# A change to a kernel

A Trainium2 kernel in Tile for eight cores. Each change is traced through the code before it is run; then its result is given, and at the end why.

## The inputs

From the reference program:

~~~python
kernel_name = 'mk_seq_preln_d1_jaxref_r8_8f780b'
~~~

The reference program's inputs, by name, type and shape, before any split over the cores:

~~~text
L0_attn_x: bfloat16 [4, 1024, 128]
L0_attn_ln_w: bfloat16 [128]
L0_attn_ln_b: bfloat16 [128]
L0_attn_wq: bfloat16 [16, 128, 8]
L0_attn_wk: bfloat16 [16, 128, 8]
L0_attn_wv: bfloat16 [16, 128, 8]
L0_attn_wo: bfloat16 [128, 128]
L0_ffn_rw: bfloat16 [8, 128]
L0_ffn_rb: bfloat16 [8]
L0_ffn_w1: bfloat16 [8, 128, 512]
L0_ffn_b1: bfloat16 [8, 512]
L0_ffn_w2: bfloat16 [8, 512, 128]
L0_ffn_b2: bfloat16 [8, 128]
L0_ffn_sw1: bfloat16 [128, 512]
L0_ffn_sb1: bfloat16 [512]
L0_ffn_sw2: bfloat16 [512, 128]
L0_ffn_sb2: bfloat16 [128]
~~~

## The kernel

This version passes the check below.

~~~python
from concourse import mybir, bass
F32 = mybir.dt.float32
BF = mybir.dt.bfloat16
H16 = mybir.dt.float16
U32 = mybir.dt.uint32
I32 = mybir.dt.int32
ACT = mybir.ActivationFunctionType
ALU = mybir.AluOpType
AX = mybir.AxisListType
ET = mybir.EngineType
EPS = 1e-5
CAP = 512.0
SC = 1.0 / (8.0 ** 0.5)
SLO, SHI = 1e-30, 1e30
PAY = 68
def input_shard_spec():
    return {"L0_attn_x": (("core_a", "core_b"), None, None)}
def kernel(tc, ins, outs):
    nc = tc.nc
    pid = nc.partition_id()
    par = pid % 2
    V, G, PE, S = nc.vector, nc.gpsimd, nc.tensor, nc.scalar
    with tc.tile_pool(name="sb", bufs=1) as sb, \
            tc.tile_pool(name="wk", bufs=2) as wk, \
            tc.tile_pool(name="pp", bufs=8) as ppool, \
            tc.tile_pool(name="ps", bufs=1, space=bass.MemoryType.PSUM) as ps:
        xd = ins["L0_attn_x"]
        x_k = sb.tile([128, 8, 128], BF, name="x_k")
        x_o = sb.tile([128, 4, 128], BF, name="x_o")
        x_rows = xd[0]
        x_par = x_rows.rearrange("(t p two) d -> two p t d", two=2, p=128)
        x_blk = x_rows.rearrange("(k p) d -> p k d", p=128)
        nc.sync.dma_start(out=x_k[:, 0:2], in_=x_blk[:, 0:2])
        nc.scalar.dma_start(out=x_k[:, 2:4], in_=x_blk[:, 2:4])
        lnwb = sb.tile([128, 2], BF, name="lnwb")
        nc.sync.dma_start(out=lnwb[:, 0:1], in_=ins["L0_attn_ln_w"][:].rearrange("(p o) -> p o", o=1))
        nc.sync.dma_start(out=lnwb[:, 1:2], in_=ins["L0_attn_ln_b"][:].rearrange("(p o) -> p o", o=1))
        wraw = {}
        for nm, eng in (("q", nc.scalar), ("k", nc.sync), ("v", nc.sync)):
            w = sb.tile([128, 16, 8], BF, name="wraw_" + nm)
            eng.dma_start(out=w[:], in_=ins["L0_attn_w" + nm][:].rearrange("h d e -> d h e"))
            wraw[nm] = w[:].rearrange("p h e -> p (h e)")
        nc.sync.dma_start(out=x_k[:, 4:8], in_=x_blk[:, 4:8])
        nc.sync.dma_start(out=x_o[:], in_=x_par[bass.ds(par, 1)].rearrange("o p t d -> p (o t) d"))
        wo_raw = sb.tile([128, 128], BF, name="wo_raw")
        nc.sync.dma_start(out=wo_raw[:], in_=ins["L0_attn_wo"][:])
        rw_raw = sb.tile([8, 128], BF, name="rw_raw")
        nc.sync.dma_start(out=rw_raw[:], in_=ins["L0_ffn_rw"][:])
        rb_bc = sb.tile([128, 8], BF, name="rb_bc")
        nc.sync.dma_start(out=rb_bc[:], in_=ins["L0_ffn_rb"][:].rearrange("(o e) -> o e", o=1).broadcast_to([128, 8]))
        w1r = sb.tile([128, 9, 512], BF, name="w1r")
        w1l = sb.tile([128, 9, 512], BF, name="w1l")
        b1r = sb.tile([9, 512], BF, name="b1r")
        w2r = sb.tile([128, 9, 4, 128], BF, name="w2r")
        b2blk = sb.tile([128, 4, 128], BF, name="b2blk")
        nc.sync.dma_start(out=w1r[:, 0:8, :], in_=ins["L0_ffn_w1"][:].rearrange("e d f -> d e f"))
        nc.sync.dma_start(out=w1l[:, 0:8, :], in_=ins["L0_ffn_w1"][:, 127:128, :].rearrange("e o f -> o e f").broadcast_to([128, 8, 512]))
        nc.sync.dma_start(out=w1r[:, 8, :], in_=ins["L0_ffn_sw1"][:])
        nc.sync.dma_start(out=w1l[:, 8, :], in_=ins["L0_ffn_sw1"][127:128, :].broadcast_to([128, 512]))
        nc.sync.dma_start(out=b1r[0:8, :], in_=ins["L0_ffn_b1"][:])
        nc.sync.dma_start(out=b1r[8:9, :], in_=ins["L0_ffn_sb1"][:].rearrange("(o f) -> o f", o=1))
        nc.sync.dma_start(out=w2r[:, 0:8], in_=ins["L0_ffn_w2"][:].rearrange("e (c p) d -> p e c d", c=4))
        nc.sync.dma_start(out=w2r[:, 8], in_=ins["L0_ffn_sw2"][:].rearrange("(c p) d -> p c d", c=4))
        G.memset(b2blk[:], 0.0)
        for t in range(4):
            nc.sync.dma_start(out=b2blk[32 * t:32 * t + 8, t, :], in_=ins["L0_ffn_b2"][:])
            nc.sync.dma_start(out=b2blk[32 * t + 8:32 * t + 9, t, :], in_=ins["L0_ffn_sb2"][:].rearrange("(o f) -> o f", o=1))
        mhalf = sb.tile([128, 4], F32, name="mhalf")
        epsb = sb.tile([128, 1], F32, name="epsb")
        sd = sb.tile([128, 2], F32, name="sd")
        dmy = sb.tile([128, 1], F32, name="dmy")
        jmp = sb.tile([128, 128], F32, name="jmp")
        bi = sb.tile([128, 16], F32, name="bi")
        mi = sb.tile([128, 64], F32, name="mi")
        iota8 = sb.tile([128, 8], F32, name="iota8")
        id16 = sb.tile([128, 128], H16, name="id16")
        bml = sb.tile([128, 16], F32, name="bml")
        bm = sb.tile([128, 16], H16, name="bm")
        BM = sb.tile([128, 16, 128], H16, name="BM")
        ln_wb = sb.tile([128, 2], F32, name="ln_wb")
        cm2 = sb.tile([128, 2, 64], BF, name="cm2")
        zz = sb.tile([128, 512], BF, name="zz")
        VA = sb.tile([128, 8, 16, 10], H16, name="VA")
        pz = [sb.tile([128, 16, 128], BF, name="pz%d" % i) for i in range(2)]
        m127 = sb.tile([128, 2], F32, name="m127")
        id32 = sb.tile([128, 128], F32, name="id32")
        strict_m1 = sb.tile([128, 128], BF, name="strict_m1")
        incl_m1 = sb.tile([128, 128], BF, name="incl_m1")
        Mp = sb.tile([128, 4, 32], BF, name="Mp")
        onesb = sb.tile([128, 128], BF, name="onesb")
        smask = sb.tile([128, 8, 16], BF, name="smask")
        idb = sb.tile([128, 128], BF, name="idb")
        cmask = sb.tile([128, 64], BF, name="cmask")
        def consts_a():
            G.iota(bi[:], pattern=[[-8, 16]], base=0, channel_multiplier=1, allow_small_or_imprecise_dtypes=True)
            G.iota(jmp[:], pattern=[[1, 128]], base=0, channel_multiplier=-1, allow_small_or_imprecise_dtypes=True)
            G.iota(mi[:], pattern=[[2, 64]], base=0, channel_multiplier=-1, allow_small_or_imprecise_dtypes=True)
            G.iota(iota8[:], pattern=[[1, 8]], base=0, channel_multiplier=0, allow_small_or_imprecise_dtypes=True)
            V.memset(zz[:], 0.0)
            V.memset(mhalf[:], -0.5)
            V.memset(epsb[:], EPS * EPS / (1.0 + EPS))
            V.memset(VA[:, :, :, 8:9], 1.0)
            V.tensor_single_scalar(bml[:], bi[:], 7.0, op=ALU.is_le)
            V.scalar_tensor_tensor(bm[:], bi[:], 0.0, bml[:], ALU.is_ge, ALU.mult)
            V.tensor_single_scalar(id16[:], jmp[:], 0.0, op=ALU.is_equal)
            V.tensor_copy(BM[:, 0:8], bm[:, 0:8].unsqueeze(2).broadcast_to([128, 8, 128]))
            G.tensor_copy(BM[:, 8:16], bm[:, 8:16].unsqueeze(2).broadcast_to([128, 8, 128]))
        def consts_b():
            V.tensor_single_scalar(cm2[:, 0, :], mi[:], 0.0, op=ALU.is_ge)
            V.tensor_single_scalar(cm2[:, 1, :], mi[:], -1.0, op=ALU.is_ge)
            V.tensor_copy(cmask[:], cm2[:, bass.ds(par, 1), :].rearrange("p o f -> p (o f)"))
            V.tensor_copy(idb[:], id16[:])
        def consts_e():
            V.tensor_single_scalar(m127[:, 1:2], jmp[:, 0:1], -126.5, op=ALU.is_le)
            V.tensor_single_scalar(m127[:, 0:1], jmp[:, 0:1], -126.5, op=ALU.is_ge)
            V.tensor_single_scalar(id32[:], jmp[:], 0.0, op=ALU.is_equal)
        def consts_f():
            G.tensor_scalar(strict_m1[:], jmp[:], 0.0, 1.0, ALU.is_gt, ALU.subtract)
            G.tensor_scalar(incl_m1[:], jmp[:], 0.0, 1.0, ALU.is_ge, ALU.subtract)
            G.memset(onesb[:], 1.0)
            G.memset(Mp[:], 0.0)
            G.memset(smask[:], 1.0)
            G.memset(smask[:, :, 0:1], 0.0)
        KT = sb.tile([128, 1024], H16, name="KT")
        QBD = sb.tile([128, 4, 16, 128], H16, name="QBD")
        zx = sb.tile([128, 4, 128], F32, name="zx")
        x1 = sb.tile([128, 4, 128], F32, name="x1")
        uT = sb.tile([128, 512], H16, name="uT")
        mine = sb.tile([128, PAY], BF, name="mine")
        rwT = sb.tile([128, 8], F32, name="rwT")
        w1c = sb.tile([128, 9, 4, 128], H16, name="w1c")
        prepd = {}
        def go(f, *a):
            for _ in f(*a) or ():
                pass
        def prep_lnA(t, agg=True):
            st = wk.tile([128, 2, 6], F32, name="st")
            mv = wk.tile([128, 2, 2], F32, name="mv")
            for i in range(2):
                V.bn_stats(st[:, i, :], x_k[:, 2 * t + i, :])
            prepd[t] = (st, mv)
            if agg:
                prep_lnA2(t)
        def prep_lnA2(t):
            st, mv = prepd[t]
            for i in range(2):
                V.bn_aggr(mv[:, i, :], st[:, i, :])
            rs = wk.tile([128, 2], F32, name="rs")
            prepd[t] = (mv, rs)
            if t > 1:
                prep_eps(t)
        def prep_eps(t):
            mv = prepd[t][0]
            V.tensor_single_scalar(mv[:, :, 1], mv[:, :, 1], EPS * EPS / (1.0 + EPS), op=ALU.add)
        def prep_sd(t):
            mv, rs = prepd[t]
            S.activation(sd[:], mv[:, :, 1], ACT.Sqrt, bias=epsb[:])
        def prep_rs(t):
            V.reciprocal(prepd[t][1][:], sd[:])
        def prep_pow(t):
            mv, rs = prepd[t]
            G.tensor_tensor(rs[:], mv[:, :, 1], mhalf[:, 0:2], ALU.pow)
        yns = {}
        def prep_lnB(t, eng=None, ii=(0, 1)):
            eng = eng or (V if t < 2 else G)
            mv, rs = prepd[t]
            if 0 in ii:
                yns[t] = wk.tile([128, 2, 128], H16, name="yn")
            for i in ii:
                eng.tensor_scalar(yns[t][:, i], x_k[:, 2 * t + i, :], mv[:, i, 0:1], rs[:, i:i + 1], ALU.subtract, ALU.mult)
        def prep_trP(t, tag="misc"):
            yn = yns.pop(t)
            tp = ps.tile([128, 2, 128], H16, name="tp", tag="misc") if tag == "misc" else \
                ps.tile([128, 2, 512], F32, name="sc", tag="sc", bufs=3)[:, 0, 0:128].bitcast(H16).rearrange("p (a b) -> p a b", a=2)
            for i in range(2):
                PE.transpose(tp[:, i, :], yn[:, i], id16[:])
            prepd[t] = tp
        def prep_trV(t):
            tp = prepd[t]
            yT = wk.tile([128, 2, 128], H16, name="yT")
            V.tensor_scalar(yT[:], tp[:], ln_wb[:, 0:1], ln_wb[:, 1:2], ALU.mult, ALU.add)
            prepd[t] = yT
        def prep_tr(t):
            prep_trP(t)
            yield
            prep_trV(t)
        def prep_q(t):
            prep_qP(t)
            yield
            prep_qV(t)
        def prep_qP(t):
            qp = ps.tile([128, 256], F32, name="qp", tag="misc")
            PE.matmul(qp[:], lhsT=wraw["q"], rhs=prepd[t][:].rearrange("p a b -> p (a b)"), start=True, stop=True)
            qts[t] = qp
        def prep_qV(t):
            qp = qts[t]
            QT = wk.tile([128, 128], H16, name="QT")
            V.tensor_copy(QT[:], qp[:].rearrange("p (i two) -> p two i", two=2)[:, bass.ds(par, 1), :].rearrange("p o i -> p (o i)"))
            qts[t] = QT
        def prep_k(t):
            kp = ps.tile([128, 256], F32, name="kp", tag="acc" if t == 0 else "misc")
            PE.matmul(kp[:], lhsT=wraw["k"], rhs=prepd[t][:].rearrange("p a b -> p (a b)"), start=True, stop=True)
            yield
            (S.copy if t == 0 else V.tensor_copy)(KT[:, t * 256:(t + 1) * 256], kp[:])
        qts = {}
        def qbd(t, h0, h1, eng=V):
            eng.tensor_tensor(QBD[:, t, h0:h1, :], qts[t][:].unsqueeze(1).broadcast_to([128, h1 - h0, 128]), BM[:, h0:h1, :], ALU.mult)
        def prep_v(t):
            yT = prepd[t]
            vp = ps.tile([128, 2, 128], F32, name="vp", tag="acc" if t == 0 else "misc")
            for j in range(2):
                PE.matmul(vp[:, j, :], lhsT=yT[:, j, :], rhs=wraw["v"], start=True, stop=True)
            yield
            V.tensor_copy(VA[:, 2 * t:2 * t + 2, :, 0:8], vp[:].rearrange("p j (h e) -> p j h e", e=8))
        ownd = {}
        def own_st(t):
            st = wk.tile([128, 2, 6], F32, name="st4")
            mv = sb.tile([128, 2, 2], F32, name="mv4_%d" % t)
            for i in range(2):
                V.bn_stats(st[:, i, :], x_o[:, t + i, :])
            for i in range(2):
                V.bn_aggr(mv[:, i, :], st[:, i, :])
            V.tensor_single_scalar(mv[:, :, 1], mv[:, :, 1], EPS, op=ALU.add)
            rs = sb.tile([128, 2], F32, name="rs4_%d" % t)
            G.tensor_tensor(rs[:], mv[:, :, 1], mhalf[:, 0:2], ALU.pow)
            for i in range(2):
                ownd[t + i] = (mv[:, i, 0:1], rs[:, i:i + 1])
        def own_zx(t):
            mu, rs = ownd[t]
            zt = wk.tile([128, 128], F32, name="zt")
            G.tensor_scalar(zt[:], x_o[:, t, :], mu, rs, ALU.subtract, ALU.mult)
            G.tensor_tensor(zx[:, t, :], zt[:], x_o[:, t, :], ALU.add)
        def rw_prep():
            rp = ps.tile([128, 8], BF, name="rp", tag="misc")
            PE.transpose(rp[:], rw_raw[:], idb[0:8, 0:8])
            yield
            V.tensor_copy(rwT[:], rp[:])
        b1h = sb.tile([9, 512], H16, name="b1h")
        def w1_prep(e):
            V.tensor_tensor(w1c[:, e].rearrange("p c f -> p (c f)"), w1r[:, e, :], w1l[:, e, :], ALU.subtract)
            if e == 0:
                G.tensor_copy(b1h[:], b1r[:])
            if e == 8:
                nc.sync.dma_start(out=w1c[127:128].rearrange("p e c f -> p e (c f)"), in_=b1h[:])
        units = []
        for t in range(4):
            diag = [(t, 2 * t, 0, False), (t, 2 * t, 1, False), (t, 2 * t + 1, 0, True)]
            old = [(t, kb, hg, False) for kb in range(2 * t) for hg in range(2)]
            units += old[:8] + diag + old[8:]
        def scores(u):
            t, kb, hg, half = u
            sc = ps.tile([128, 2, 512], F32, name="sc", tag="sc", bufs=3)
            for b_ in range(2):
                if half:
                    rhs = QBD[:, t, 8 * b_:8 * b_ + 8, 64:128]
                    o = sc[:, b_, :].rearrange("p (h q) -> p h q", q=64)
                else:
                    h0 = 8 * hg + 4 * b_
                    rhs = QBD[:, t, h0:h0 + 4, :]
                    o = sc[:, b_, :].rearrange("p (h q) -> p h q", q=128)
                PE.matmul(o, lhsT=KT[:, kb * 128:(kb + 1) * 128], rhs=rhs, start=True, stop=True)
            return sc
        def expo(u, sc):
            t, kb, hg, half = u
            p = ppool.tile([128, 1024], BF, name="p")
            S.activation(p[:], sc[:].rearrange("p a b -> p (a b)"), ACT.Exp, scale=SC)
            return p
        def mask(u, p):
            t, kb, hg, half = u
            if half:
                pv = p[:].rearrange("p (h q) -> p h q", q=64)
                V.tensor_tensor(pz[t % 2][:, :, 64:128], pv, cmask[:].unsqueeze(1).broadcast_to([128, 16, 64]), ALU.mult)
                return pz[t % 2]
            if kb == 2 * t:
                pv = p[:].rearrange("p (h q) -> p h q", q=128)
                (V if t > 0 or hg else G).tensor_tensor(pv[:, :, 0:64], pv[:, :, 0:64], cmask[:].unsqueeze(1).broadcast_to([128, 8, 64]), ALU.mult)
            return p
        acc = {}
        def av(u, p):
            t, kb, hg, half = u
            if "a" not in acc:
                acc["a"] = ps.tile([128, 2, 16, 16], F32, name="acc", tag="acc")
            a = acc["a"]
            if t not in acc:
                acc[t] = True
                PE.matmul(a[:, t % 2].rearrange("p a b -> p (a b)"), lhsT=zz[:, 0:128], rhs=zz[:, 0:256], start=True, stop=False, skip_group_check=True)
            if half:
                for h in range(16):
                    PE.matmul(a[:, t % 2, h, 0:9], lhsT=p[:, h, :], rhs=VA[:, kb, h, 0:9], start=False, stop=False, skip_group_check=True)
            else:
                for k in range(8):
                    h = 8 * hg + k
                    PE.matmul(a[:, t % 2, h, 0:9], lhsT=p[:, k * 128:(k + 1) * 128], rhs=VA[:, kb, h, 0:9], start=False, stop=False, skip_group_check=True)
        pd = {}
        def post0a(t):
            aS = wk.tile([128, 16, 9], F32, name="aS")
            V.tensor_copy(aS[:], acc["a"][:, t % 2, :, 0:9])
            pd[t] = aS
        def post0(t):
            rec = wk.tile([128, 16], F32, name="rec")
            at = wk.tile([128, 16, 8], H16, name="at")
            src = pd[t] if t < 3 else acc["a"][:, t % 2]
            V.reciprocal(rec[:], src[:, :, 8])
            V.tensor_tensor(at[:], src[:, :, 0:8], rec[:].unsqueeze(2).broadcast_to([128, 16, 8]), ALU.mult)
            pd[t] = at
            aSd[t] = rec
        aSd = {}
        def guard(t):
            rec = aSd[t]
            okl = wk.tile([128, 16], F32, name="okl")
            V.tensor_single_scalar(okl[:], rec[:], SLO, op=ALU.is_ge)
            ok = wk.tile([128, 16], F32, name="ok")
            V.scalar_tensor_tensor(ok[:], rec[:], SHI, okl[:], ALU.is_le, ALU.mult)
            with nc.allow_low_precision("counts up to 16 are exact in bf16"):
                V.tensor_reduce(mine[:, 64 + t:65 + t], ok[:], AX.X, ALU.add)
        def post1(t):
            at = pd[t]
            atp = ps.tile([128, 128], H16, name="atp", tag="misc")
            PE.transpose(atp[:], at[:].rearrange("p h e -> p (h e)"), id16[:])
            yield
            aT = wk.tile([128, 128], H16, name="aT")
            V.tensor_copy(aT[:], atp[:])
            pd[t] = aT
        def post2(t):
            aT = pd[t]
            op = ps.tile([128, 128], F32, name="op", tag="misc")
            PE.matmul(op[:], lhsT=aT[:], rhs=wo_raw[:], start=True, stop=True)
            yield
            V.tensor_tensor(x1[:, t, :], op[:], zx[:, t, :], ALU.add)
            st = wk.tile([128, 6], F32, name="st2")
            V.bn_stats(st[:], x1[:, t, :])
            mv = wk.tile([128, 2], F32, name="mv2")
            V.bn_aggr(mv[:], st[:])
            rs = wk.tile([128, 1], F32, name="rs2")
            V.tensor_single_scalar(mv[:, 1:2], mv[:, 1:2], EPS, op=ALU.add)
            G.tensor_tensor(rs[:], mv[:, 1:2], mhalf[:, 0:1], ALU.pow)
            pd[t] = (mv, rs)
        def post2b(t):
            mv, rs = pd[t]
            u = wk.tile([128, 128], F32, name="u")
            V.tensor_scalar(u[:], x1[:, t, :], mv[:, 0:1], rs[:], ALU.subtract, ALU.mult)
            pd[t] = u
        def post3(t):
            u = pd[t]
            up = ps.tile([128, 128], F32, name="up", tag="misc")
            PE.transpose(up[:], u[:], id32[:])
            yield
            u32 = wk.tile([128, 128], F32, name="u32")
            V.tensor_copy(u32[:], up[:])
            pd[t] = u32
        def post4(t):
            u32 = pd[t]
            lg = ps.tile([128, 8], F32, name="lg", tag="misc")
            PE.matmul(lg[:], lhsT=u32[:], rhs=rwT[:], start=True, stop=False)
            PE.matmul(lg[:], lhsT=id16[:], rhs=rb_bc[:], start=False, stop=True)
            yield
            mx = wk.tile([128, 8], F32, name="mx")
            V.max(mx[:], lg[:])
            ix = wk.tile([128, 8], U32, name="ix")
            V.max_index(ix[:], mx[:], lg[:])
            V.tensor_tensor(mine[:, 0:64].rearrange("p (s t e) -> p s t e", s=2, t=4)[:, :, t, :], iota8[:].unsqueeze(1).broadcast_to([128, 2, 8]),
                            ix[:, 0:2].unsqueeze(2).broadcast_to([128, 2, 8]), ALU.is_equal)
        def post5(t):
            V.tensor_scalar(uT[:, t * 128:(t + 1) * 128], pd[t][:], m127[:, 0:1], m127[:, 1:2], ALU.mult, ALU.add)
        with tc.manual_schedule():
            consts_a()
            wps = ps.tile([128, 2, 512], F32, name="wps", tag="sc", bufs=3)
            def warm(k, n=512):
                for _ in range(k):
                    PE.matmul(wps[:, 0, 0:n], lhsT=zz[:, 0:128], rhs=zz[:, 0:n], start=True, stop=True)
            warm(8)
            warm(1, 64)
            prep_lnA(0)
            prep_sd(0)
            prep_lnA(1, False)
            prep_rs(0)
            prep_lnA2(1)
            S.activation(dmy[:], mhalf[:, 0:1], ACT.Exp)
            S.copy(pz[1][:, :, 0:64], zz[:, 0:64].unsqueeze(1).broadcast_to([128, 16, 64]))
            prep_lnB(0)
            prep_eps(1)
            prep_pow(1)
            prep_trP(0)
            V.tensor_scalar(ln_wb[:, 0:1], lnwb[:, 0:1], (1.0 + EPS) ** -0.5, None, ALU.mult)
            V.tensor_copy(ln_wb[:, 1:2], lnwb[:, 1:2])
            prep_trV(0)
            prep_qP(0)
            go(prep_k, 0)
            prep_lnB(1, V, (0,))
            prep_lnB(1, G, (1,))
            prep_qV(0)
            qbd(0, 12, 16, G)
            qbd(0, 0, 4)
            prep_trP(1, "sc")
            qbd(0, 4, 8)
            warm(1)
            scs = {0: scores(units[0])}
            qbd(0, 8, 12)
            prep_trV(1)
            scs[1] = scores(units[1])
            prep_qP(1)
            consts_b()
            prep_qV(1)
            G.memset(pz[0][:, :, 0:64], 0.0)
            side = {}
            def at_iter(n, f, *a):
                side.setdefault(n, []).append((f, a))
            sched = [
                (0, qbd, 1, 0, 8), (0, qbd, 1, 8, 16), (0, prep_v, 0), (0, prep_k, 1),
                (1, prep_lnA, 2), (1, prep_pow, 2),
                (2, prep_v, 1), (2, prep_lnB, 2, G, (0,)),
                (3, prep_lnB, 2, V, (1,)), (3, own_st, 0), (3, own_zx, 0),
                (5, prep_tr, 2),
                (6, post0a, 0), (6, prep_q, 2),
                (7, qbd, 2, 0, 8), (7, qbd, 2, 8, 16), (7, rw_prep),
                (8, post0, 0),
                (9, post1, 0), (9, prep_lnA, 3), (9, prep_pow, 3),
                (10, prep_lnB, 3, G, (0,)),
                (11, post2, 0), (11, consts_e), (11, prep_lnB, 3, V, (1,)),
                (12, prep_tr, 3), (12, own_zx, 1),
                (13, post0a, 1), (13, prep_k, 2), (13, post2b, 0),
                (14, own_st, 2), (14, post3, 0), (14, consts_f),
                (15, post0, 1), (15, prep_q, 3),
                (16, qbd, 3, 0, 8), (16, post4, 0), (16, own_zx, 2),
                (17, qbd, 3, 8, 16), (17, post1, 1), (17, post5, 0),
                (18, prep_v, 2),
                (19, post2, 1), (19, own_zx, 3),
                (21, post2b, 1), (21, post3, 1),
                (22, post4, 1),
                (23, post5, 1), (23, prep_k, 3), (23, w1_prep, 0), (23, guard, 0),
                (24, post0a, 2), (24, w1_prep, 1),
                (25, post0, 2), (25, w1_prep, 2),
                (26, post1, 2), (26, w1_prep, 3),
                (27, post2, 2), (27, w1_prep, 4), (27, w1_prep, 5),
                (28, w1_prep, 6), (28, w1_prep, 7), (28, prep_v, 3),
                (29, w1_prep, 8),
                (30, post2b, 2), (30, post3, 2),
                (31, guard, 1),
                (32, post4, 2), (32, guard, 2),
                (33, post5, 2),
            ]
            for it in sched:
                at_iter(it[0], it[1], *it[2:])
            hsd = {}
            hps = {}
            def hA_mm(e, cp):
                sc = ps.tile([128, 2, 512], F32, name="sc", tag="sc", bufs=3)
                for c in range(2):
                    PE.matmul(sc[:, c, 0:384], lhsT=w1c[:, e, 2 * cp + c, :], rhs=uT[:, 0:384], start=True, stop=True)
                hps[e, cp] = sc
            def hA_act(e, cp):
                if e not in hsd:
                    hsd[e] = wk.tile([128, 4, 384], BF, name="hs", bufs=5)
                S.activation(hsd[e][:, 2 * cp:2 * cp + 2, :], hps.pop((e, cp))[:, :, 0:384], ACT.Gelu)
            N = len(units)
            LAG = 3
            ps_ = {}
            nav = 0
            pend = []
            for n, u in enumerate(units):
                p = expo(u, scs.pop(n))
                if n + 2 < N:
                    scs[n + 2] = scores(units[n + 2])
                for g in pend:
                    next(g, None)
                gens = [f(*a) for f, a in side.get(n, [])]
                pend = [g for g in gens if g is not None]
                if any(f is prep_q for f, a in side.get(n, [])):
                    for g in pend:
                        next(g)
                ps_[n] = (u, mask(u, p))
                if n >= N - 2:
                    hA_mm(0, n - N + 2)
                for _ in range(2):
                    lag = min(LAG, max(1, N - n))
                    if nav in (3, 10, 21):
                        lag += 1
                    if nav <= n - lag:
                        av(*ps_.pop(nav))
                        nav += 1
                if not any(f is prep_q for f, a in side.get(n, [])):
                    for g in pend:
                        next(g)
            for n in range(nav, N):
                av(*ps_.pop(n))
            M = sb.tile([128, 4, 9], F32, name="M")
            ysb = {}
            def ffn_hA(e, cps=(0, 1)):
                for cp in cps:
                    hA_mm(e, cp)
                    hA_act(e, cp)
            yps = {}
            def ymm(e, ks=(0, 1, 2)):
                hs = hsd[e]
                if ks[0] == 0:
                    yps[e] = ps.tile([128, 3, 128], F32, name="y", tag="acc" if e in (0, 1, 3, 5, 7) else "misc")
                y = yps[e]
                for k in ks:
                    for c in range(4):
                        PE.matmul(y[:, k, :], lhsT=hs[:, c, k * 128:(k + 1) * 128], rhs=w2r[:, e, c, :], start=(c == 0), stop=(c == 3))
                if ks[-1] == 2:
                    hsd.pop(e)
            def yev(e):
                yy = sb.tile([128, 3, 128], BF, name="ysb%d" % e)
                V.tensor_copy(yy[:], yps.pop(e)[:])
                ysb[e] = yy
            def bias():
                V.tensor_copy(Mp[:, :, 0:9], M[:])
                sc = ps.tile([128, 2, 512], F32, name="sc", tag="sc", bufs=3)
                mt = sc[:, 0, :].bitcast(BF)[:, 0:128]
                PE.transpose(mt, Mp[:].rearrange("p t e -> p (t e)"), idb[:])
                MT = wk.tile([128, 128], BF, name="MT", bufs=1)
                V.tensor_copy(MT[:], mt)
                yield
                PE.matmul(sc[:, 1, :], lhsT=MT[:], rhs=b2blk[:].rearrange("p t d -> p (t d)"), start=True, stop=True)
                yield
                V.tensor_tensor(x1[:].rearrange("p t d -> p (t d)"), x1[:].rearrange("p t d -> p (t d)"), sc[:, 1, :], ALU.add)
            def comb01(e):
                nv = 2 if e < 3 else 1
                for t in range(nv):
                    V.scalar_tensor_tensor(x1[:, t, :], ysb[e][:, t, :], M[:, t, e:e + 1], x1[:, t, :], ALU.mult, ALU.add)
            xg = sb.tile([128, 2, 128], F32, name="xg")
            def combG(e, t, first=False):
                mb = M[:, t, e:e + 1].broadcast_to([128, 128])
                if first:
                    G.tensor_tensor(xg[:, t - 1, :], ysb[e][:, t, :], mb, ALU.mult)
                else:
                    xt = wk.tile([128, 128], F32, name="xt")
                    G.tensor_tensor(xt[:], ysb[e][:, t, :], mb, ALU.mult)
                    G.tensor_tensor(xg[:, t - 1, :], xg[:, t - 1, :], xt[:], ALU.add)
            def addG(t):
                G.tensor_tensor(x1[:, t, :], x1[:, t, :], xg[:, t - 1, :], ALU.add)
            ys = sb.tile([128, 5, 128], F32, name="ys")
            Mi = M[:].bitcast(U32)
            def combY(e):
                y = yps.pop(e)
                V.copy_predicated(ys[:, 0:3, :], Mi[:, 0:3, e:e + 1].broadcast_to([128, 3, 128]), y[:])
            every = sb.tile([128, 8, PAY], BF, name="every")
            al = [sb.tile([128, 8, 128], BF, name="all%d" % t) for t in range(4)]
            ccd = {}
            def exchange():
                cc = ccd["cc"]
                inc = cc.remote_dma_broadcast_einops(every[:], mine[:], remote_sem=cc.sems[4], repeat="R p f -> S p R f")
                cc.wait_inc(cc.sems[4], inc, acquire=[every[:]])
            odst = outs[0][:].rearrange("b (t p h) d -> t p b (h d)", t=4, h=2)
            outt = [sb.tile([128, 128], BF, name="out%d" % t) for t in range(4)]
            def send(t):
                cc = ccd["cc"]
                V.tensor_tensor(outt[t][:], x1[:, t, :], ys[:, t, :], ALU.add)
                for g, (p0, p1) in enumerate(((0, 128),) if t < 3 else ((0, 64), (64, 128))):
                    sem = cc.sems[t] if g == 0 else cc.sems[5]
                    inc = cc.remote_dma_broadcast_einops(al[t][p0:p1], outt[t][p0:p1], remote_sem=sem, repeat="R p f -> S p R f")
                    cc.wait_inc(sem, inc, acquire=[al[t][p0:p1]])
                    nc.sync.dma_start(out=odst[t][p0:p1], in_=al[t][p0:p1].rearrange("p (b h) d -> p b (h d)", h=2))
            evh = every[:].rearrange("p (b h) f -> p b h f", h=2)
            def Eh(k, h):
                return evh[:, :, h, 32 * k:32 * k + 32]
            E1 = every[:, :, 0:32]
            E2 = every[:, :, 32:64]
            rt = {}
            def te(x):
                return x.rearrange("p b (t e) -> p b t e", e=8)
            def prefix_a(A0, A1, key):
                s1 = wk.tile([128, 8, 16], BF, name="s1")
                V.tensor_tensor(s1[:].rearrange("p e (b t) -> p b t e", t=4), te(A0), te(A1), ALU.add)
                inc_ = wk.tile([128, 8, 16], BF, name="inc_")
                V.tensor_tensor_scan(inc_[:].rearrange("p e b -> p (e b)"), smask[:].rearrange("p e b -> p (e b)"),
                                     s1[:].rearrange("p e b -> p (e b)"), 0.0, ALU.mult, ALU.add)
                rt["s" + key] = (A0, A1, s1, inc_)
            def prefix_b(key, total):
                A0, A1, s1, inc_ = rt["s" + key]
                P = ps.tile([128, 2, 512], F32, name="P" + key, tag="sc", bufs=3)[:, 0, 0:264].rearrange("p (s e) -> p s e", e=8)
                Pv = P[:, 0:32, :].rearrange("p (b h t) e -> p h b t e", b=4, h=2)
                s1v = s1[:].rearrange("p e (b t) -> p b t e", t=4)
                incv = inc_[:].rearrange("p e (b t) -> p b t e", t=4)
                def mm(out, lhsT, rhs, st):
                    PE.matmul(out, lhsT=lhsT, rhs=rhs, start=st, stop=False, skip_group_check=True)
                mm(Pv[:, 0], strict_m1[:], s1v, True)
                mm(Pv[:, 0], onesb[:], incv, False)
                mm(Pv[:, 1], onesb[:], incv, True)
                mm(Pv[:, 1], strict_m1[:], te(A1), False)
                mm(Pv[:, 1], incl_m1[:], te(A0), False)
                if total:
                    mm(P[:, 32, :], onesb[:], inc_[:, :, 15], True)
                rt["P" + key] = P
            def route1b():
                P1 = rt["P1"]
                ovE = wk.tile([128, 8, 32], BF, name="ovE")
                V.scalar_tensor_tensor(ovE[:], P1[:, 0:32, :].rearrange("p (r t) e -> p r (t e)", t=4), CAP, E1, ALU.is_ge, ALU.mult)
                ovf = sb.tile([128, 32], BF, name="ovf")
                with nc.allow_low_precision("sums of one-hots"):
                    V.tensor_reduce(ovf[:], ovE[:].rearrange("p r (t e) -> p (r t) e", e=8), AX.X, ALU.add)
                E2m = sb.tile([128, 8, 32], BF, name="E2m")
                V.tensor_tensor(te(E2m[:]), te(E2), ovf[:].rearrange("p (r t) -> p r t", t=4).unsqueeze(3).broadcast_to([128, 8, 4, 8]), ALU.mult)
                E2h = E2m[:].rearrange("p (b h) f -> p b h f", h=2)
                prefix_a(E2h[:, :, 0], E2h[:, :, 1], "2")
                used = sb.tile([128, 8], F32, name="used")
                V.tensor_single_scalar(used[:], P1[:, 32, :], CAP, op=ALU.min)
                kp = sb.tile([128, 4, 8], F32, name="kp")
                V.tensor_tensor(kp[:].rearrange("p t e -> p (t e)"), E1[:, bass.ds(pid, 1)].rearrange("p o f -> p (o f)"),
                                ovE[:, bass.ds(pid, 1)].rearrange("p o f -> p (o f)"), ALU.subtract)
                rt.update(ovf=ovf, used=used, E2m=E2m, kp=kp)
            def route2b():
                ovf, used, E2m, kp, P2 = rt["ovf"], rt["used"], rt["E2m"], rt["kp"], rt["P2"]
                ow = bass.ds(pid * 4, 4)
                e2o = E2m[:, bass.ds(pid, 1)].rearrange("p o (t e) -> p (o t) e", e=8)
                pu = wk.tile([128, 4, 8], F32, name="pu")
                V.tensor_tensor(pu[:], P2[:, ow, :], used[:].unsqueeze(1).broadcast_to([128, 4, 8]), ALU.add)
                V.tensor_tensor(pu[:], pu[:], e2o, ALU.mult)
                val = wk.tile([128, 4], F32, name="val")
                V.tensor_reduce(val[:], pu[:], AX.X, ALU.add)
                tk = wk.tile([128, 4], F32, name="tk")
                V.tensor_single_scalar(tk[:], val[:], CAP, op=ALU.is_lt)
                V.scalar_tensor_tensor(M[:, :, 8], val[:], CAP, ovf[:, ow], ALU.is_ge, ALU.mult)
                m2 = wk.tile([128, 4, 8], F32, name="m2")
                V.tensor_tensor(m2[:], e2o, tk[:].unsqueeze(2).broadcast_to([128, 4, 8]), ALU.mult)
                V.tensor_tensor(M[:, :, 0:8], m2[:], kp[:], ALU.add)
            hB = {}
            def ffn_hB(e):
                ne = min(2, 9 - e)
                sc = ps.tile([128, 2, 512], F32, name="sc", tag="sc", bufs=3)
                for k in range(ne):
                    for c in range(4):
                        PE.matmul(sc[:, k, c * 128:(c + 1) * 128], lhsT=w1c[:, e + k, c, :], rhs=uT[:, 384:512], start=True, stop=True)
                hs = wk.tile([128, 2, 4, 128], BF, name="hsB", bufs=5)
                S.activation(hs[:, 0:ne].rearrange("p a c f -> p a (c f)"), sc[:, 0:ne, :], ACT.Gelu)
                hB[e] = hs
            ypB = {}
            def ymmB(e, tag):
                ne = min(2, 9 - e)
                if tag == "sc":
                    y = ps.tile([128, 2, 512], F32, name="sc", tag="sc", bufs=3)[:, 0, 0:256].rearrange("p (k d) -> p k d", k=2)
                else:
                    y = ps.tile([128, 2, 128], F32, name="yB", tag=tag)
                hs = hB.pop(e)
                for k in range(ne):
                    for c in range(4):
                        PE.matmul(y[:, k, :], lhsT=hs[:, k, c, :], rhs=w2r[:, e + k, c, :], start=(c == 0), stop=(c == 3))
                ypB[e] = y
            def combB(e):
                ne = min(2, 9 - e)
                V.copy_predicated(ys[:, 3:3 + ne, :], Mi[:, 3, e:e + ne].unsqueeze(2).broadcast_to([128, ne, 128]), ypB.pop(e)[:, 0:ne, :])
            flag = sb.tile([1, 1], I32, name="flag")
            def unsafe_a():
                cnt = wk.tile([128, 1], F32, name="cnt")
                V.tensor_reduce(cnt[:], every[:, :, 64:68], AX.XY, ALU.add)
                bad = wk.tile([128, 1], BF, name="bad")
                V.tensor_single_scalar(bad[:], cnt[:], 511.5, op=ALU.is_lt)
                rt["bad"] = bad
            def unsafe_b():
                PE.matmul(rt["P2"][:, 32, 0:1], lhsT=onesb[:], rhs=rt["bad"][:], start=True, stop=True, skip_group_check=True)
            def tail(slow):
                with tc.collective(replica_groups=[list(range(8))], shared_outs=[every[:]] + [a[:] for a in al], sems=6) as cc:
                    ccd["cc"] = cc
                    if slow:
                        hA_mm(0, 0)
                        hA_mm(0, 1)
                    hA_act(0, 0)
                    hA_act(0, 1)
                    ffn_hA(1, (0,))
                    G.memset(ys[:], 0.0)
                    if not slow:
                        post0(3)
                    go(post1, 3)
                    go(post2, 3)
                    ffn_hA(1, (1,))
                    ffn_hA(2, (0,))
                    ymm(0)
                    ffn_hA(2, (1,))
                    if not slow:
                        guard(3)
                    post2b(3)
                    yev(0)
                    go(post3, 3)
                    ffn_hA(3, (0,))
                    ymm(1, (0,))
                    go(post4, 3)
                    exchange()
                    post5(3)
                    ffn_hA(3, (1,))
                    ymm(1, (1, 2))
                    yev(1)
                    ffn_hA(4)
                    ymm(2)
                    prefix_a(Eh(0, 0), Eh(0, 1), "1")
                    unsafe_a()
                    yev(2)
                    prefix_b("1", True)
                    ffn_hA(5)
                    ymm(3)
                    ffn_hA(6, (0,))
                    route1b()
                    yev(3)
                    ymm(4)
                    prefix_b("2", False)
                    unsafe_b()
                    ffn_hA(6, (1,))
                    route2b()
                    if not slow:
                        V.tensor_copy(flag[:], rt["P2"][0:1, 32, 0:1])
                    yev(4)
                    for e in range(5):
                        combG(e, 2, e == 0)
                    combG(3, 1, True)
                    combG(4, 1)
                    ffn_hA(7, (0,))
                    ymm(5)
                    ffn_hA(7, (1,))
                    combY(5)
                    bg = bias()
                    ffn_hA(8)
                    next(bg)
                    comb01(0)
                    ymm(6)
                    combY(6)
                    next(bg)
                    ffn_hB(0)
                    comb01(1)
                    ffn_hB(2)
                    ymm(7)
                    next(bg, None)
                    combY(7)
                    ffn_hB(4)
                    ymm(8)
                    comb01(2)
                    addG(2)
                    addG(1)
                    ffn_hB(6)
                    comb01(3)
                    combY(8)
                    ymmB(0, "acc")
                    ffn_hB(8)
                    comb01(4)
                    send(1)
                    send(0)
                    ymmB(2, "misc")
                    combB(0)
                    send(2)
                    ymmB(4, "acc")
                    combB(2)
                    ymmB(6, "sc")
                    ymmB(8, "sc")
                    combB(4)
                    combB(6)
                    V.tensor_tensor(x1[:, 3, :], x1[:, 3, :], ys[:, 4, :], ALU.add)
                    combB(8)
                    send(3)
            tail(False)
        n_unsafe = nc.values_load(flag[0:1, 0:1], min_val=0, max_val=128)
        with tc.If(n_unsafe > 0):
            ng2 = sb.tile([128, 2, 256], BF, name="ng2")
            qi = sb.tile([128, 256], F32, name="qi")
            G.iota(qi[:], pattern=[[1, 256]], base=0, channel_multiplier=-2, allow_small_or_imprecise_dtypes=True)
            V.tensor_scalar(ng2[:, 0, :], qi[:], 0.0, -1e30, ALU.is_gt, ALU.mult)
            V.tensor_scalar(ng2[:, 1, :], qi[:], 1.0, -1e30, ALU.is_gt, ALU.mult)
            ngq = sb.tile([128, 256], BF, name="ngq")
            V.tensor_copy(ngq[:], ng2[:, bass.ds(par, 1), :].rearrange("p o f -> p (o f)"))
            for t in range(4):
                nk = 2 * t + 2
                at = wk.tile([128, 16, 8], H16, name="at")
                for h in range(16):
                    sc = ps.tile([128, 2, 512], F32, name="sc", tag="sc", bufs=3)
                    for c in range((nk + 3) // 4):
                        w = min(512, nk * 128 - 512 * c)
                        PE.matmul(sc[:, c, 0:w], lhsT=QBD[:, t, h, :], rhs=KT[:, 512 * c:512 * c + w], start=True, stop=True)
                    scf = sc[:].rearrange("p a b -> p (a b)")
                    sS = wk.tile([128, 1024], F32, name="sS", bufs=1)
                    if t > 0:
                        V.tensor_copy(sS[:, 0:256 * t], scf[:, 0:256 * t])
                    V.tensor_tensor(sS[:, 256 * t:256 * t + 256], scf[:, 256 * t:256 * t + 256], ngq[:], ALU.add)
                    nm = wk.tile([128, 1], F32, name="nm")
                    V.tensor_reduce(nm[:], sS[:, 0:nk * 128], AX.X, ALU.max)
                    V.tensor_single_scalar(nm[:], nm[:], -SC, op=ALU.mult)
                    p = ppool.tile([128, 1024], BF, name="p")
                    S.activation(p[:, 0:nk * 128], sS[:, 0:nk * 128], ACT.Exp, bias=nm[:], scale=SC)
                    a = ps.tile([128, 16], F32, name="accs", tag="acc")
                    for kb in range(nk):
                        tp = ps.tile([128, 128], BF, name="tps", tag="misc")
                        PE.transpose(tp[:], p[:, kb * 128:(kb + 1) * 128], idb[:])
                        pT = wk.tile([128, 128], BF, name="pT")
                        V.tensor_copy(pT[:], tp[:])
                        PE.matmul(a[:, 0:9], lhsT=pT[:], rhs=VA[:, kb, h, 0:9], start=(kb == 0), stop=(kb == nk - 1))
                    rc = wk.tile([128, 1], F32, name="rc")
                    V.reciprocal(rc[:], a[:, 8:9])
                    V.tensor_scalar(at[:, h, :], a[:, 0:8], rc[:], None, ALU.mult)
                pd[t] = at
                if t < 3:
                    for f in (post1, post2, post2b, post3, post4, post5):
                        go(f, t)
            tail(True)
~~~

## The check

Each version is built for the chip and then run in the instruction-level simulator with its race detector on. The run must end, and the outputs must be finite and agree with the reference within bounds. A version can fail by a data race, a semaphore race, a deadlock, NaN or inf, wrong values, a read of memory that it has not written, or a refusal by the build. The simulator fills memory that was never written with NaN and refuses most reads of bytes that still belong to an earlier tile. Tile gives a tile its slot at its first write; tiles of one tag take their slots in the order in which the code first writes them, while other ready work may be reordered; a deadlock over slots is found when the kernel is built. The race detector takes semaphore waits and drains, with what follows from them, as order. Queue order serves between TensorE's matmuls and transposes, except in the row-tile case below; on another engine it does not order a compute instruction's write after an earlier compute instruction's read, whatever the distance. It also counts as data races, when nothing orders them, two engines on one PSUM bank and 32-partition quadrant, reads included; two matmuls from different row tiles of one tiling mode into one bank and quadrant; and two Pool instructions in which different Q7 cores both read or both write the same 16 partitions, the cores being counted from each operand's start partition. A wait on an engine's compute instruction covers its earlier compute instructions. Most reads of SBUF or PSUM bytes last written under another tensor's name are refused, padding included.

## Change 1, to the kernel above

~~~diff
--- before.py
+++ after.py
@@ -425,18 +425,18 @@
                 (17, qbd, 3, 8, 16), (17, post1, 1), (17, post5, 0),
                 (18, prep_v, 2),
                 (19, post2, 1), (19, own_zx, 3),
-                (21, post2b, 1), (21, post3, 1),
-                (22, post4, 1),
-                (23, post5, 1), (23, prep_k, 3), (23, w1_prep, 0), (23, guard, 0),
-                (24, post0a, 2), (24, w1_prep, 1),
-                (25, post0, 2), (25, w1_prep, 2),
-                (26, post1, 2), (26, w1_prep, 3),
-                (27, post2, 2), (27, w1_prep, 4), (27, w1_prep, 5),
+                (21, post2b, 1),
+                (22, post3, 1), (22, w1_prep, 0),
+                (23, post4, 1), (23, w1_prep, 1),
+                (24, post0a, 2), (24, prep_k, 3), (24, post5, 1), (24, w1_prep, 2),
+                (25, post0, 2), (25, w1_prep, 3), (25, guard, 0),
+                (26, post1, 2), (26, w1_prep, 4), (26, w1_prep, 5),
+                (27, post2, 2), (27, guard, 1),
                 (28, w1_prep, 6), (28, w1_prep, 7), (28, prep_v, 3),
                 (29, w1_prep, 8),
-                (30, post2b, 2), (30, post3, 2),
-                (31, guard, 1),
-                (32, post4, 2), (32, guard, 2),
+                (30, post2b, 2), (30, guard, 2),
+                (31, post3, 2),
+                (32, post4, 2),
                 (33, post5, 2),
             ]
             for it in sched:
~~~

### Trace

1. The diff has one hunk, in `sched`, and it only moves entries.
   - `post3(1)` goes 21 to 22, `post4(1)` 22 to 23, `post5(1)` 23 to 24 and `prep_k(3)` 23 to 24. Tags: PSUM "misc" (bufs=1), wk "u32", "mx" and "ix", plus `uT`, `KT` and `mine`.
   - `w1_prep` 0 to 5 start one trip earlier, at 22 to 26. They touch `w1c` and `b1h`.
   - `guard(0)` goes 23 to 25, after `post0(2)`. `guard(1)` goes 31 to 27 and `guard(2)` 32 to 30. Tags: wk "rec", "okl" and "ok" (bufs=2), plus `mine`.
   - `post3(2)` goes 30 to 31, while `post4(2)` stays at 32 and `post5(2)` at 33.

2. Trip count. The units number 3 for t=0, 4+3=7 for t=1, 8+3=11 for t=2 and 12+3=15 for t=3, so N=36 and n runs 0 to 35. Every moved entry sits at 33 or below and is executed. In each trip plain functions run at `gens = [f(*a) for f, a in side.get(n, [])]`, in list order. A generator runs its first half at the end of the trip and its second half at the start of the next, in `for g in pend: next(g, None)`.

3. Does any trip now leave two "misc" tiles open, which has one slot?
   - 22 has post3(1), 23 post4(1), 24 prep_k(3), 26 post1(2) and 27 post2(2).
   - 28 has prep_v(3), 31 post3(2) and 32 post4(2).
   - The other moved functions are not generators. Each trip has one open generator, and its evacuation at the next trip's start precedes the next first half. The "misc" rotation is sound.

4. Does the t=1 chain still carry the right value in `pd[1]`?
   - `post2(1)` ends at the start of 20, and post2b(1) at 21 puts u into `pd[1]`.
   - post3(1) transposes u at the end of 22; u32 is written at the start of 23.
   - post4(1) issues its matmuls at the end of 23, and `post5(1)` in trip 24 reads the same u32.
   - `uT[:, 128:256]` is needed only by `hA_mm` at n=34.
   The values agree.

5. Same question for t=2. post2(2) ends at the start of 28, post2b(2) runs at 30, and post3(2) goes from the end of 31 to the start of 32. post4(2) runs from the end of 32 to the start of 33, where V.max and V.max_index finish; post5(2) then runs in 33, before n=34. The third u32 needs the slot of t=0's, whose last reader is post5(0) at 17. This chain closes.

6. `prep_k(3)` is evacuated at the start of 25 into `KT[:, 768:1024]`. Which scores need it? Units for t=3 start at index 21: eight old (kb 0 to 3), three diagonal at indices 29 to 31 (kb 6, 6, 7), then four old (kb 4, 5). `scores(units[29])` is issued at n=27, two trips later. Its input yT(3), the fourth yT, holds its slot through prep_v(3) at 28. KT is ready in time.

7. `w1_prep` 0 to 8 all remain, each once and in order. `b1h` is written at e=0, and the DMA of row 127 is issued at e=8, trip 29. Only issue times differ, so the bytes keep their writers.

8. Now the "rec" tag. `post0` does `rec = wk.tile([128, 16], F32, name="rec")` and stores it as `aSd[t]`; wk has bufs=2. First writes come as follows:
   - rec(0) at n=8, slot A;
   - rec(1) at n=15, slot B;
   - rec(2) at n=25, which must take the slot of rec(0);
   - rec(3) in the tail, which takes that of rec(1).

   Who still reads rec(0) when rec(2) is first written? `guard(0)` does `rec = aSd[t]`, then `V.tensor_single_scalar(okl[:], rec[:], SLO, op=ALU.is_ge)` and `V.scalar_tensor_tensor(ok[:], rec[:], SHI, okl[:], ALU.is_le, ALU.mult)`. Before the change it ran at 23, two trips ahead of `post0(2)`.

9. Trip 25 by hand after the change: the list is post0(2), w1_prep(3), guard(0). The VectorE stream then has:
   - `V.reciprocal(rec[:], src[:, :, 8])`, the first write of rec(2);
   - the `at` multiply;
   - the w1_prep(3) subtract;
   - the two reads of rec(0).

   The reciprocal needs the slot that rec(0) occupies. That slot is released only after all accessors of rec(0), guard(0)'s two reads included. Those reads stand behind the reciprocal on the same engine, and the Trainium skill's VectorE queue is strict FIFO, so they cannot pass it. The wait therefore closes on itself.

10. Could ordering freedom undo the cycle by moving guard(0) ahead? It depends on nothing later than rec(0), so a free scheduler could take it as ready work. But the whole loop is traced under `with tc.manual_schedule():`, and the code places work by hand through `side` and `pend`, which indicates that the traced order is the order kept. Its builder code is not printed, so this is the one residual doubt. Another "rec" slot cannot help: B belongs to rec(1), whose reader guard(1) runs later still, at 27.

11. Would the overlap instead give stale data? rec(2) cannot get its slot while rec(0) has an outstanding reader, so no overwritten rec(0) reaches guard(0). The failure takes the form of a slot never becoming free, which is found when the kernel is built.

12. Remaining guards: guard(1) at 27 reads rec(1) before post0(3) in the tail; guard(2) at 30 reads rec(2), allocated at 25. The "okl" and "ok" tiles are read within each guard, and the `mine` columns 64 to 67 are written before `exchange`. These add no further fault.

13. Weighing: the tag rotations of "misc", "u32" and "yT" hold, and so do the KT and uT deadlines. The one break is the third `rec` at trip 25, placed ahead of the last reader of the first `rec` on the same in-order engine with two slots. If the manual order is kept, it is certain on every run and precedes any simulation. The forecast is a slot deadlock at build; passing remains possible only if the builder reorders guard(0) in front.

Verdict before the run: it deadlocks (chance of passing: 8 in 100).

### Result

The version deadlocked.

~~~text
concourse.bass_interp.DeadlockException: Deadlock detected!
Tile rec_804 (needed by I-806, InstReciprocal from kernel.py::303) is waiting for a slot of tag 'rec' (without tag= or offset=, a tile's tag is its name) of pool 'wk' (bufs=2); all of that tag's slots are held by rec_435, rec_604.
If the tiles on a line above must be live at the same time, raise bufs= for their tag or give some of them another tag.
Core 0, ins I-807, InstTensorTensor from kernel.py::304 deadlocked waiting for instruction I-806, InstReciprocal from kernel.py::303 to complete in instruction I-807
Core 0, ins I-808, InstTensorTensor from kernel.py::240 deadlocked waiting for instruction I-807, InstTensorTensor from kernel.py::304 to start in instruction I-808
Core 0, ins I-810, InstTensorScalarPtr from kernel.py::311 deadlocked waiting for instruction I-808, InstTensorTensor from kernel.py::240 to start in instruction I-810
Core 0, ins I-812, InstTensorScalarPtr from kernel.py::313 deadlocked waiting for instruction I-810, InstTensorScalarPtr from kernel.py::311 to complete in instruction I-812
Core 0, ins I-813, InstTensorReduce from kernel.py::315 deadlocked waiting for instruction I-812, InstTensorScalarPtr from kernel.py::313 to complete in instruction I-813
Core 0, ins I-836, InstTensorTensor from kernel.py::240 deadlocked waiting for instruction I-813, InstTensorReduce from kernel.py::315 to start in instruction I-836
Core 0, ins I-837, InstTensorTensor from kernel.py::240 deadlocked waiting for instruction I-836, InstTensorTensor from kernel.py::240 to start in instruction I-837
Core 0, ins I-847, InstMatmult from kernel.py::319 deadlocked waiting for instruction I-807, InstTensorTensor from kernel.py::304 to complete in instruction I-847
Core 0, ins I-851, InstMatmult from kernel.py::261 deadlocked waiting for instruction I-847, InstMatmult from kernel.py::319 to start in instruction I-851
Core 0, ins I-852, InstMatmult from kernel.py::261 deadloc
~~~

## Trying a fix

Step 9 found it: I-806 is the reciprocal of `post0(2)`, rec_804 the third `rec`, rec_435 and rec_604 the first two; I-810 and I-812 are the reads in `guard(0)`. Those reads must precede rec_804; entry order within trip 25 suffices, keeping every trip number.

~~~diff
--- before.py
+++ after.py
@@ -430,5 +430,5 @@
                 (23, post4, 1), (23, w1_prep, 1),
                 (24, post0a, 2), (24, prep_k, 3), (24, post5, 1), (24, w1_prep, 2),
-                (25, post0, 2), (25, w1_prep, 3), (25, guard, 0),
+                (25, guard, 0), (25, post0, 2), (25, w1_prep, 3),
                 (26, post1, 2), (26, w1_prep, 4), (26, w1_prep, 5),
                 (27, post2, 2), (27, guard, 1),
~~~

Plain entries run in list order, so both reads of the first `rec` now precede the reciprocal of `post0(2)` on VectorE and the slot comes free. `guard(1)` at 27 precedes `post0(3)` in the tail, so the fourth `rec` is safe too. No tile or byte is added. The moved "misc" generators still close one per trip, and `uT` is complete before trip 34. A hidden fault in those moves is the remaining risk, and looks small. Chance of passing: 94 in 100.

The patched version passed the check.

The run confirms that two slots suffice once `guard(0)` leads trip 25; the patched version was not run on a chip. The patch cures the fault and gives up only the place of `guard(0)` behind `post0(2)` and `w1_prep(3)`. "must precede rec_804" holds for two slots only: a third, by `bufs=` on `rec`, is another place to mend. "`uT` is complete before trip 34" is false: only columns 0 to 383 are, and `post5(3)` writes the rest in the tail.

## Why change 1 failed

The deciding rule is that Tile releases a slot only after every accessor of its tile. The two slots come from `wk`, opened with `bufs=2`, since `rec = wk.tile([128, 16], F32, name="rec")` gives no count of its own. In the passing kernel `(23, guard, 0)` stood before `(25, post0, 2)`, and `(31, guard, 1)` before the tail's `post0(3)`. Change 1 put the two reads in `guard(0)`, the last accessors of the first `rec`, behind the reciprocal of `post0(2)` on VectorE, and that reciprocal waits for their slot.

On a chip. The build stops while the instructions are being ordered, so no program exists and nothing reaches a chip.

The trace in hindsight. Steps 8 and 9 decided it, and the message confirms them. Step 10 rested on unprinted builder code; the message settles that doubt, since the reads of `guard(0)` are held behind the reciprocal. Step 11's choice of a blocked slot over stale data is settled too.

Step 2 is too general: in trips 6 and 15, which hold `prep_q`, a generator's first half runs before `mask`, not at the end of the trip. No moved generator is there, so the verdict does not depend on it. Step 4 says that `uT[:, 128:256]` is needed only at n=34. That is its first use: `hA_mm` reads the columns again at n=35 and in the tail, which leaves the deadline as it was.

Step 12 lists guards 1 and 2 only, but its claim about `mine` holds once `guard(3)` in the tail is counted. The failing version never ran the waits of steps 3 to 7. The patched version keeps every entry in its trip and reorders only trip 25, and its pass bears those rotations and deadlines out.

To carry over. When a hand-ordered schedule moves a late reader of a pooled tile, count the first writes of that tag against its `bufs` and check that no access to the old tile has to wait, through its engine's order or through its own dependencies, for the first write that reuses the slot.
